# A change to a kernel

A Trainium2 kernel in raw Bass. Each change is traced through the code before it is run; then its result is given, and at the end why.

## The inputs

From the reference program:

~~~python
kernel_name = 'mk_perceiver_d1_seqx_r4_97f606'
~~~

The reference program's inputs, by name, type and shape:

~~~text
x: float32 [1, 128, 256]
ctx_1024: float32 [1, 12544, 256]
L0_xattn_Wq: float32 [256, 256]
L0_xattn_bq: float32 [256]
L0_xattn_Wk: float32 [256, 256]
L0_xattn_bk: float32 [256]
L0_xattn_Wv: float32 [256, 256]
L0_xattn_bv: float32 [256]
L0_xattn_Wo: float32 [256, 256]
L0_xattn_bo: float32 [256]
L0_attn_in_proj_w: float32 [1024, 256]
L0_attn_in_proj_b: float32 [1024]
L0_attn_conv_w: float32 [512, 1, 4]
L0_attn_conv_b: float32 [512]
L0_attn_dt_w: float32 [512, 512]
L0_attn_dt_b: float32 [512]
L0_attn_b_w: float32 [512, 512]
L0_attn_c_w: float32 [512, 512]
L0_attn_A_log: float32 [512]
L0_attn_D_param: float32 [512]
L0_attn_out_w: float32 [256, 512]
L0_attn_out_b: float32 [256]
L0_ffn_W_exp: float32 [256, 1024]
L0_ffn_b_exp: float32 [1024]
L0_ffn_up_weights: float32 [10, 512, 2, 2]
L0_ffn_up_bias: float32 [1024]
L0_ffn_down_weights: float32 [10, 512, 2, 2]
L0_ffn_W_con: float32 [1024, 256]
L0_ffn_b_con: float32 [256]
L0_ffn_down_bias: float32 [256]
~~~

## The kernel

This version passes the check below. Parts that the changes do not touch are left out, as marked.

~~~python
from contextlib import ExitStack
import concourse.bass as bass
from concourse import mybir
F32 = mybir.dt.float32
F32R = mybir.dt.float32r
ALU = mybir.AluOpType
ACT = mybir.ActivationFunctionType
AX_X = mybir.AxisListType.X
P = 128
D = 256
DC = D // P
NQ = 128
NK = 12544
H = 16
DH = D // H
TK = 128
CT = 2
CK = TK * CT
NCH = NK // CK
GP = 4
VW = 32
STACK = 3
K_COPIES = 2 * GP
ONE_ROW = 32 * STACK
INNER = 512
IC = INNER // P
TAPS = 4
HID = 1024
HC = HID // P
STAGES = 10
LN_EPS = 1e-5
SUM_LIMIT = 1e30
WARM = (12, 20, 8, 10, 2)
assert NCH * CK == NK and NCH % 2 == 1 and H * DH == D and 4 * 32 == P
def perceiver_block(nc: bass.Bass, A):
    with ExitStack() as ctx:
        def sb(name, shape, dt=F32):
            return ctx.enter_context(nc.sbuf_tensor(name, shape, dt))
        def pb(name, shape, dt=F32):
            return ctx.enter_context(nc.psum_tensor(name, shape, dt))
        def sem(name):
            return ctx.enter_context(nc.semaphore(name))
        ident = sb("ident", [P, P])
        side = sb("side", [P, 2])
        x_tok = sb("x_tok", [P, D])
# ... lines 46 to 52 left out
        wv = sb("wv", [P, DC, D])
# ... lines 54 to 56 left out
        wv_hi = sb("wv_hi", [P, DC, D], F32R)
        wv_lo = sb("wv_lo", [P, DC, D], F32R)
# ... lines 59 to 63 left out
        q_hi = sb("q_hi", [P, 2, 2, NQ], F32R)
        q_lo = sb("q_lo", [P, 2, 2, NQ], F32R)
        q_stack = sb("q_stack", [P, 2, GP, 2, NQ], F32R)
# ... lines 67 to 69 left out
        k_hi = [sb(f"k_hi{i}", [P, 2, CK], F32R) for i in range(2)]
# ... lines 71 to 73 left out
        mx = sb("mx", [P, H])
# ... lines 75 to 81 left out
        ok = sb("ok", [P, H])
# ... lines 83 to 115 left out
        down_y = [sb(f"down_y{i}", [P, HID]) for i in range(2)]
        prod = [sb(f"prod{i}", [P, HID]) for i in range(2)]
        stage_w = [sb(f"stage_w{i}", [P, 2, HID]) for i in range(2)]
        e_con = [t[:, :, :, :].rearrange("p t h c -> p (t h c)").rearrange("p (m d) -> p m d", d=D) for t in v_sb]
# ... lines 120 to 123 left out
        acc = pb("acc", [P, 4, NQ])
        scores = [pb(f"scores{i}", [P, 2 * 512]) for i in range(2)]
        k_ps = [pb(f"k_ps{i}", [P, 2, CK]) for i in range(2)]
        v_ps = pb("v_ps", [P, CT, D])
        mixer_w_in = sem("mixer_w_in")
        x_in, consts_in, wq_in, wk_in, wv_in, wo_in, mixer_in, ffn_in = (sem(n) for n in (
            "x_in", "consts_in", "wq_in", "wk_in", "wv_in", "wo_in", "mixer_in", "ffn_in"))
        raw_in = [sem("raw_in0"), sem("raw_in1")]
        stacked = [sem("stacked0"), sem("stacked1")]
        wk_split, wv_split = sem("wk_split"), sem("wv_split")
        split_hi, split = sem("split_hi"), sem("split")
        k_done, v_done = sem("k_done"), sem("v_done")
        k_hi_done, k_lo_done = sem("k_hi_done"), sem("k_lo_done")
        v_ready = sem("v_ready")
        scored, exped, weighed = sem("scored"), sem("exped"), sem("weighed")
        pool_const = sem("pool_const")
        xn_ready, xn_turned, xn_T_ready = sem("xn_ready"), sem("xn_turned"), sem("xn_T_ready")
        var_ready, std_ready = sem("var_ready"), sem("std_ready")
        q_done, q_ready, q_stacked = sem("q_done"), sem("q_ready"), sem("q_stacked")
        max_scored, max_read, max_turned, shift_ready, shift_in = (sem(n) for n in (
            "max_scored", "max_read", "max_turned", "shift_ready", "shift_in"))
        acc_copied, acc_turned, attn_ready, attn_turned, attn_T_ready, wo_done, x1_ready = (sem(n) for n in (
            "acc_copied", "acc_turned", "attn_ready", "attn_turned", "attn_T_ready", "wo_done", "x1_ready"))
        in_done_x, in_done_z, halved, conv_ready, conv_tanhed, z_tanhed, u_ready = (sem(n) for n in (
            "in_done_x", "in_done_z", "halved", "conv_ready", "conv_tanhed", "z_tanhed", "u_ready"))
        dt_done, b_done, c_done, dt_abs, dt_log, dt_arg, decay_ready, b_ready, c_ready, neg_a_ready = (
            sem(n) for n in ("dt_done", "b_done", "c_done", "dt_abs", "dt_log", "dt_arg", "decay_ready",
                             "b_ready", "c_ready", "neg_a_ready"))
        y_ready, out_proj_done, h_done, h_ready, gelu_ready, con_done, y_out_ready, out_written = (
            sem(n) for n in ("y_ready", "out_proj_done", "h_done", "h_ready", "gelu_ready", "con_done",
                             "y_out_ready", "out_written"))
        stage_in = [sem("stage_in0"), sem("stage_in1")]
        ok_ready, ok_turned, ok_known = sem("ok_ready"), sem("ok_turned"), sem("ok_known")
        (g_raw, g_hi, g_split, g_k, g_k_hi, g_k_copied, g_k_lo, g_scored, g_read, g_v, g_v_ready, g_exped,
         g_weighed, g_turned, g_shift, g_shift_in, g_zeroed, g_acc_copied, g_acc_turned, g_attn,
         g_attn_turned, g_attn_T, g_wo_done, g_maxed) = (sem("g_" + n) for n in (
             "raw", "hi", "split", "k", "k_hi", "k_copied", "k_lo", "scored", "read", "v", "v_ready", "exped",
             "weighed", "turned", "shift", "shift_in", "zeroed", "acc_copied", "acc_turned", "attn",
             "attn_turned", "attn_T", "wo_done", "maxed"))
        g_step = sem("g_step")
# ... lines 164 to 166 left out
        butterflies_done = sem("butterflies_done")
        e_turned, e_copied = sem("e_turned"), sem("e_copied")
        dve_step, act_step = sem("dve_step"), sem("act_step")
        def row_on_all(name):
            return A[name].partition_broadcast(P)
        def per_channel(tile, n, width):
            return tile[:, 0:n].unsqueeze(2).broadcast_to([P, n, width])
        block = ctx.enter_context(nc.Block())
        LAST = NCH - 1
        class Chunk:
            def __init__(self, c, par, nth, number=None):
                self.c, self.par, self.nth, self.number = c, par, nth, number
            def later(self, n):
                return Chunk(self.c + n, (self.par + n) % 2, self.nth + (n + self.par) // 2,
                             None if self.number is None else self.number + n)
            def has(self, n):
                return self.number is None or self.number + n <= LAST
        def peeled(c):
            return Chunk(c, c % 2, c // 2 + 1, c)
        def over_chunks(eng, step):
            step(peeled(0))
            with eng.Fori(0, (NCH - 5) // 2) as n:
                step(Chunk(2 * n + 1, 1, n + 1))
                step(Chunk(2 * n + 2, 0, n + 2))
            for c in range(NCH - 4, NCH):
                step(peeled(c))
        def wait_from(eng, s, value, k, first):
            if k.number is None or k.number >= first:
                eng.wait_ge(s, value)
        def unless_ok(eng, general):
            eng.wait_ge(ok_known, 1)
            good = eng.value_load(ok_flag[0:1, 0:1], min_val=0, max_val=1)
            with eng.If(good == 0):
                general()
            with eng.Else():
                eng.nop()
        @block.sync
        def _(sp):
            def load_context(k):
                wait_from(sp, split, k.c - 1, k, 2)
                sp.dma_start(raw[k.par][:, :, :],
                             A["ctx"][bass.ds(k.c, 1), :, :, :].rearrange("c p k n -> (c p) k n")
                             ).then_inc(raw_in[k.par], 16)
            def copy_k_hi(par, copied):
                for r in range(2):
                    for j in range(GP):
                        sp.dma_start(k_stack[par][32 * r:32 * r + 32, :, j, :].bitcast(F32),
                                     k_hi[par][32 * j:32 * j + 32, :, :].bitcast(F32)).then_inc(copied, 16)
            def load_shift(landed):
                sp.dma_start(q_stack[ONE_ROW:ONE_ROW + 1, :, :, :, :].rearrange("o g j s q -> o (g j s q)")
                             .bitcast(F32), neg_max[:, :].bitcast(F32)).then_inc(landed, 16)
            def stack_k(k):
                sp.wait_ge(k_hi_done, k.c + 1)
                wait_from(sp, scored, 4 * k.c - 4, k, 2)
                copy_k_hi(k.par, stacked[k.par])
            sp.dma_start(x_tok[:, :], A["x"][0]).then_inc(x_in, 16)
            sp.dma_start(ident[:, :], A["ident"]).then_inc(consts_in, 16)
            sp.dma_start(wk[:, :, :], A["wk"]).then_inc(wk_in, 16)
            load_context(peeled(0))
            sp.dma_start(bk[:, :], A["bk"]).then_inc(wk_in, 16)
            sp.dma_start(side[:, :], A["side"]).then_inc(consts_in, 16)
            sp.dma_start(wq[:, :, :], A["wq"]).then_inc(wq_in, 16)
            sp.dma_start(bq[:, :], A["bq"]).then_inc(wq_in, 16)
            load_context(peeled(1))
            sp.dma_start(wv[:, :, :], A["wv"]).then_inc(wv_in, 16)
            for t in range(CT):
                sp.dma_start(bv2[:, t, :], row_on_all("bv")).then_inc(wv_in, 16)
            stack_k(peeled(0))
            sp.wait_ge(q_ready, 4)
            for r, part in enumerate((q_hi, q_lo, q_hi)):
                for j in range(GP):
                    sp.dma_start(q_stack[32 * r:32 * r + 32, :, j, :, :].bitcast(F32),
                                 part[32 * j:32 * j + 32, :, :, :].bitcast(F32)).then_inc(q_stacked, 16)
            load_context(peeled(2))
            load_context(peeled(3))
            stack_k(peeled(1))
            sp.dma_start(wo[:, :, :], A["wo"]).then_inc(wo_in, 16)
            sp.dma_start(bo[:, :], row_on_all("bo")).then_inc(wo_in, 16)
            sp.wait_ge(pool_const, 1)
            sp.wait_ge(shift_ready, 1)
            load_shift(shift_in)
            def load_late():
                for to, name in ((in_w, "in_w"), (conv_w, "conv_w")):
                    sp.dma_start(to[:, :, :], A[name]).then_inc(mixer_in, 16)
                for to, name in ((in_b, "in_b"), (conv_b, "conv_b"), (dt_b, "dt_b"), (a_log, "a_log"),
                                 (d_par, "d_par")):
                    sp.dma_start(to[:, :], A[name]).then_inc(mixer_in, 16)
                for to, name in ((dt_w, "dt_w"), (b_w, "b_w"), (c_w, "c_w"), (out_w, "out_w")):
                    sp.dma_start(to[:, :, :], A[name]).then_inc(mixer_w_in, 16)
                sp.dma_start(out_b[:, :], row_on_all("out_b")).then_inc(mixer_w_in, 16)
                sp.dma_start(up_bias[:, :], A["up_bias"]).then_inc(ffn_in, 16)
                sp.dma_start(out_bias[:, 0, :], row_on_all("b_con")).then_inc(ffn_in, 16)
                sp.dma_start(out_bias[:, 1, :], row_on_all("down_bias")).then_inc(ffn_in, 16)
            def step(k):
                if k.has(4):
                    load_context(k.later(4))
                if k.has(2):
                    stack_k(k.later(2))
                if k.number == LAST - 2:
                    load_late()
            over_chunks(sp, step)
            def general():
                def load(n):
                    sp.dma_start(raw[0][:, :, :],
                                 A["ctx"][bass.ds(n, 1), :, :, :].rearrange("c p k n -> (c p) k n")
                                 ).then_inc(g_raw, 16)
                def sweep(before):
                    load(0)
                    with sp.Fori(0, NCH - 1) as n:
                        sp.wait_ge(g_k_hi, n + (before + 1))
                        copy_k_hi(0, g_k_copied)
                        load(n + 1)
                    sp.wait_ge(g_k_hi, before + NCH)
                    copy_k_hi(0, g_k_copied)
# ... lines 281 to 289 left out
        def _(pe):
            def times_wk(par):
                terms = ((wk_hi, c_hi), (wk_lo, c_hi), (wk_hi, c_lo))
                for g in range(2):
                    n = 0
                    for w, c in terms:
                        for kc in range(DC):
                            last = pe.matmul(k_ps[par][:, g, :], w[:, kc, g * P:(g + 1) * P],
                                             c[par][:, kc, :], start=(n == 0), stop=(n == 5))
                            n += 1
                return last
            def project_k(k):
                pe.wait_ge(split, k.c + 1)
                wait_from(pe, k_lo_done, k.c - 1, k, 2)
                times_wk(k.par).then_inc(k_done, 1)
            def times_wv(par):
                terms = ((c_hi, wv_hi), (c_hi, wv_lo), (c_lo, wv_hi))
                for t in range(CT):
                    n = 0
                    for c, w in terms:
                        for kc in range(DC):
                            last = pe.matmul(v_ps[:, t, :], c[par][:, kc, t * TK:(t + 1) * TK],
                                             w[:, kc, :], start=(n == 0), stop=(n == 5))
                            n += 1
                return last
            def project_v(k):
                pe.wait_ge(split, k.c + 1)
                wait_from(pe, v_ready, k.c, k, 1)
                times_wv(k.par).then_inc(v_done, 1)
            def times_q(par, i):
                t, g = i // 2, i % 2
                for j in range(GP):
                    last = pe.matmul(scores[i % 2][:, j * 2 * NQ:(j + 1) * 2 * NQ],
                                     k_stack[par][:, g, j, t * TK:(t + 1) * TK],
                                     q_stack[:, g, j, :, :], start=True, stop=True)
                return last
            def score(k, i):
                if i == 0:
                    pe.wait_ge(stacked[k.par], 16 * K_COPIES * k.nth)
                    pe.wait_ge(k_lo_done, k.c + 1)
                times_q(k.par, i).then_inc(scored, 1)
            def times_probs(par, i, begin=False):
                t, g = i // 2, i % 2
                for h in range(8):
                    last = pe.matmul(acc[32 * (h % 4):32 * (h % 4) + VW, 2 * g + h // 4, :],
                                     v_sb[par][:, t, 8 * g + h, :], probs[i][:, h, :],
                                     start=(begin and h < 4), stop=False, skip_group_check=True)
                return last
            def weigh(k, i, begin=False):
                times_probs(k.par, i, begin).then_inc(weighed, 1)
            def scores_by_query(b):
                for i in range(4):
                    g, j, s = b // 2, 2 * (b % 2) + i // 2, i % 2
                    last = pe.matmul(scores[b % 2][:, i * CK:(i + 1) * CK], q_stack[0:ONE_ROW, g, j, s, :],
                                     k_stack[0][0:ONE_ROW, g, j, :], start=True, stop=True)
                return last
            def out_attention(copied, turned, ready, a_turned, a_ready, done, between=lambda: None):
                pe.wait_ge(copied, 1)
                for b in range(4):
                    last = pe.transpose(scores[0][:, b * P:(b + 1) * P], acc_sb[:, b, :], ident[:, :])
                last.then_inc(turned, 1)
                pe.wait_ge(ready, 1)
                for kc in range(DC):
                    last = pe.transpose(scores[1][:, kc * NQ:(kc + 1) * NQ], attn[:, kc * P:(kc + 1) * P],
                                        ident[:, :])
                last.then_inc(a_turned, 1)
                between()
                pe.wait_ge(a_ready, 1)
                pe.wait_ge(wo_in, 32)
                for kc in range(DC):
                    last = pe.matmul(v_ps[:, 0, :], attn_T[:, kc, :], wo[:, kc, :],
                                     start=(kc == 0), stop=(kc == DC - 1))
                last.then_inc(done, 1)
            pe.wait_ge(consts_in, 32)
            def keep_warm(n):
                for _ in range(n):
                    pe.matmul(acc[:, :, :].rearrange("p a q -> p (a q)"), wk_hi[:, 0, 0:P],
                              k_stack[0][:, 0, 0:2, :].rearrange("p j n -> p (j n)"), start=True, stop=True)
            def turn_normed(nth, to):
                pe.wait_ge(xn_ready, nth)
                for kc in range(DC):
                    last = pe.transpose(to[:, kc * NQ:(kc + 1) * NQ], xn_tok[:, kc * P:(kc + 1) * P],
                                        ident[:, :])
                last.then_inc(xn_turned, 1)
                pe.wait_ge(xn_T_ready, nth)
            turn_normed(1, scores[0])
            pe.wait_ge(wk_split, 1)
            project_k(peeled(0))
            pe.wait_ge(wq_in, 32)
            for g in range(2):
                for kc in range(DC):
                    last = pe.matmul(scores[1][:, g * NQ:(g + 1) * NQ], wq[:, kc, g * P:(g + 1) * P],
                                     xn_T[:, kc, :], start=(kc == 0), stop=(kc == DC - 1))
            last.then_inc(q_done, 1)
            pe.wait_ge(wv_split, 1)
            project_v(peeled(0))
            project_k(peeled(1))
            pe.wait_ge(q_stacked, 16 * STACK * GP)
            pe.wait_ge(stacked[0], 16 * K_COPIES)
            pe.wait_ge(k_lo_done, 1)
            for b in range(4):
                if b >= 2:
                    pe.wait_ge(max_read, b - 1)
                scores_by_query(b).then_inc(max_scored, 1)
            pe.wait_ge(max_read, 4)
            pe.transpose(acc[0:H, 0, :], mx[:, :], ident[:, :]).then_inc(max_turned, 1)
            pe.wait_ge(shift_in, 16)
            pe.wait_ge(pool_const, 1)
            def step(k):
                if k.has(1):
                    project_v(k.later(1))
                for i in range(4):
                    if k.number != 0 or i >= 2:
                        pe.wait_ge(exped, 4 * k.c + i - 1)
                    score(k, i)
                    if i < 2:
                        if k.number != 0:
                            weigh(k.later(1), i + 2)
                    else:
                        if i == 2:
                            pe.wait_ge(v_ready, k.c + 1)
                        weigh(k, i - 2, begin=(k.number == 0 and i == 2))
                    if i == 1 and k.has(2):
                        project_k(k.later(2))
            over_chunks(pe, step)
            for i in (2, 3):
                pe.wait_ge(exped, 4 * LAST + i + 1)
                weigh(peeled(LAST), i)
            def turn_ok():
                pe.wait_ge(ok_ready, 1)
                pe.transpose(scores[1][0:1, 512:512 + P], ok_row[:, :], ident[:, :]).then_inc(ok_turned, 1)
            out_attention(acc_copied, acc_turned, attn_ready, attn_turned, attn_T_ready, wo_done, turn_ok)
            def general():
                with pe.Fori(0, NCH) as n:
                    pe.wait_ge(g_split, n + 1)
                    times_wk(0).then_inc(g_k, 1)
                    pe.wait_ge(g_k_copied, 16 * K_COPIES * n + 16 * K_COPIES)
                    pe.wait_ge(g_k_lo, n + 1)
                    for b in range(4):
                        if b >= 2:
                            pe.wait_ge(g_read, 4 * n + (b - 1))
                        scores_by_query(b).then_inc(g_scored, 1)
                pe.wait_ge(g_read, 4 * NCH)
                pe.transpose(acc[0:H, 0, :], mx[:, :], ident[:, :]).then_inc(g_turned, 1)
                pe.wait_ge(g_shift_in, 16)
                pe.wait_ge(g_zeroed, 1)
                with pe.Fori(0, NCH) as n:
                    pe.wait_ge(g_split, n + (NCH + 1))
                    times_wk(0).then_inc(g_k, 1)
                    times_wv(0).then_inc(g_v, 1)
                    pe.wait_ge(g_k_copied, 16 * K_COPIES * n + 16 * K_COPIES * (NCH + 1))
                    pe.wait_ge(g_k_lo, n + (NCH + 1))
                    pe.wait_ge(g_v_ready, n + 1)
                    for i in range(4):
                        times_q(0, i).then_inc(g_scored, 1)
                        pe.wait_ge(g_exped, 4 * n + (i + 1))
                        times_probs(0, i).then_inc(g_weighed, 1)
                out_attention(g_acc_copied, g_acc_turned, g_attn, g_attn_turned, g_attn_T, g_wo_done)
            unless_ok(pe, general)
            keep_warm(WARM[0])
            turn_normed(2, scores[1])
            pe.wait_ge(mixer_in, 16 * 7)
            for e in range(2 * IC):
                for kc in range(DC):
                    last = pe.matmul(scores[0][:, e * NQ:(e + 1) * NQ], in_w[:, kc, e * P:(e + 1) * P],
                                     xn_T[:, kc, :], start=(kc == 0), stop=(kc == DC - 1))
                if e == IC - 1:
                    last.then_inc(in_done_x, 1)
            last.then_inc(in_done_z, 1)
            pe.wait_ge(butterflies_done, 1)
            for b in range(4):
                if b >= 2:
                    pe.wait_ge(e_copied, b - 1)
                for i in range(4):
                    m, s = 2 * b + i // 2, i % 2
                    last = pe.transpose(k_ps[b % 2][:, i // 2, s * P:(s + 1) * P],
                                        down_y[s][:, m * P:(m + 1) * P], ident[:, :])
                last.then_inc(e_turned, 1)
            keep_warm(WARM[1])
            pe.wait_ge(mixer_w_in, 16 * 5)
            for w, to, done in ((dt_w, scores[1][:, 0:512], dt_done), (b_w, scores[1][:, 512:1024], b_done),
                                (c_w, v_ps[:, :, :].rearrange("p t n -> p (t n)"), c_done)):
                for kc in range(IC):
                    pe.wait_ge(u_ready, kc // 2 + 1)
                    for e in range(IC):
                        last = pe.matmul(to[:, e * NQ:(e + 1) * NQ], w[:, kc, e * P:(e + 1) * P], u[:, kc, :],
                                         start=(kc == 0 and e == 0), stop=(kc == IC - 1),
                                         skip_group_check=True)
                last.then_inc(done, 1)
            keep_warm(WARM[2])
            for kc in range(IC):
                pe.wait_ge(y_ready, kc // 2 + 1)
                last = pe.matmul(k_ps[0][:, 0, :], y_mix[:, kc, :], out_w[:, kc, :],
                                 start=(kc == 0), stop=(kc == IC - 1))
            last.then_inc(out_proj_done, 1)
            keep_warm(WARM[3])
            turn_normed(3, scores[1])
            for m in range(HC):
# ... lines 488 to 490 left out
                if m % 4 == 3:
                    last.then_inc(h_done, 1)
            pe.wait_ge(e_copied, 4)
            keep_warm(WARM[4])
            for m in range(HC):
# ... lines 496 to 500 left out
        def _(act):
            def round_k(par):
                for g in range(2):
                    last = act.activation(k_hi[par][:, g, :], k_ps[par][:, g, :], ACT.Identity,
                                          bias=bk[:, g:g + 1])
                return last
            def k_high(k):
                act.wait_ge(k_done, k.c + 1)
                wait_from(act, stacked[k.par], 16 * K_COPIES * (k.nth - 1), k, 2)
                round_k(k.par).then_inc(k_hi_done, 1)
            def exp_scores(i):
                return act.activation(probs[i][:, :, :].rearrange("p h q -> p (h q)"), scores[i % 2][:, :],
                                      ACT.Exp, scale=DH ** -0.5)
            def negate_maxima():
                return act.activation(neg_max[:, :], acc[0:H, 0, :], ACT.Copy, scale=-1.0)
            def root(nth):
                act.wait_ge(var_ready, nth)
                act.activation(std[:, :], var[:, :], ACT.Sqrt).then_inc(std_ready, 1)
            root(1)
            act.wait_ge(wk_in, 32)
            k_high(peeled(0))
            k_high(peeled(1))
            act.wait_ge(max_turned, 1)
            negate_maxima().then_inc(shift_ready, 1)
            def step(k):
                for i in range(4):
                    act.wait_ge(scored, 4 * k.c + i + 1)
                    if k.number != 0:
                        act.wait_ge(weighed, 4 * k.c + i - 3)
                    exp_scores(i).then_inc(exped, 1)
                    if i == 1 and k.has(2):
                        k_high(k.later(2))
            over_chunks(act, step)
            act.wait_ge(weighed, 4 * NCH)
            act.activation(acc_sb[:, :, :], acc[:, :, :], ACT.Copy).then_inc(acc_copied, 1)
            def general():
                with act.Fori(0, NCH) as n:
# ... lines 538 to 541 left out
                with act.Fori(0, NCH) as n:
                    act.wait_ge(g_k, n + (NCH + 1))
                    round_k(0).then_inc(g_k_hi, 1)
                    for i in range(4):
                        act.wait_ge(g_scored, 4 * n + (4 * NCH + i + 1))
                        exp_scores(i).then_inc(g_exped, 1)
                act.wait_ge(g_weighed, 4 * NCH)
                act.activation(acc_sb[:, :, :], acc[:, :, :], ACT.Copy).then_inc(g_acc_copied, 1)
            unless_ok(act, general)
            root(2)
            act.wait_ge(mixer_in, 16 * 7)
            act.activation(half_in_b[:, :], in_b[:, IC:2 * IC], ACT.Copy, scale=0.5).then_inc(halved, 1)
            act.activation(half_conv_w[:, :, :], conv_w[:, :, :], ACT.Copy, scale=0.5).then_inc(halved, 1)
            act.activation(half_conv_b[:, :], conv_b[:, :], ACT.Copy, scale=0.5).then_inc(halved, 1)
            act.activation(neg_a[:, :], a_log[:, :], ACT.Exp).then_inc(act_step, 1)
            act.wait_ge(act_step, 1)
            act.activation(neg_a[:, :], neg_a[:, :], ACT.Copy, scale=-1.0).then_inc(neg_a_ready, 1)
            for half in range(2):
                act.wait_ge(conv_ready, half + 1)
                act.activation(c_tanh[:, 2 * half:2 * half + 2, :], conv[:, 2 * half:2 * half + 2, :],
                               ACT.Tanh).then_inc(conv_tanhed, 1)
            act.wait_ge(in_done_z, 1)
            act.wait_ge(halved, 1)
            for e in range(IC):
                last = act.activation(z_tanh[:, e, :], scores[0][:, (IC + e) * NQ:(IC + e + 1) * NQ], ACT.Tanh,
                                      scale=0.5, bias=half_in_b[:, e:e + 1])
            last.then_inc(z_tanhed, 1)
            for b in range(4):
                act.wait_ge(e_turned, b + 1)
                act.activation(e_con[b // 2][:, 2 * (b % 2):2 * (b % 2) + 2, :], k_ps[b % 2][:, :, :],
                               ACT.Copy).then_inc(e_copied, 1)
            act.wait_ge(dt_abs, 1)
            act.activation(dt_e[:, :, :], dt_a[:, :, :], ACT.Exp, scale=-1.0).then_inc(act_step, 1)
            act.wait_ge(act_step, 2)
            act.activation(dt_e[:, :, :], dt_e[:, :, :], ACT.Ln, bias=1.0).then_inc(dt_log, 1)
            act.wait_ge(dt_arg, 1)
            act.activation(decay[:, :, :], dt_x[:, :, :], ACT.Exp).then_inc(decay_ready, 1)
            act.wait_ge(b_done, 1)
            act.activation(b_t[:, :, :].rearrange("p e n -> p (e n)"), scores[1][:, 512:1024],
                           ACT.Tanh).then_inc(b_ready, 1)
            act.wait_ge(c_done, 1)
# ... lines 583 to 590 left out
        def _(dve):
            steps = {dve_step: 0, g_step: 0}
            def chain(ins, step=dve_step):
                steps[step] += 1
                ins.then_inc(step, 1)
                dve.wait_ge(step, steps[step])
            def split_weights(hi, lo, w):
                chain(dve.tensor_copy(hi[:, :, :], w[:, :, :]))
                return dve.tensor_tensor(lo[:, :, :], w[:, :, :], hi[:, :, :], ALU.subtract)
            def high_context(par):
                return dve.tensor_copy(c_hi[par][:, :, :], raw[par][:, :, :])
            def low_context(par):
                return dve.tensor_tensor(c_lo[par][:, :, :], raw[par][:, :, :], c_hi[par][:, :, :],
                                         ALU.subtract)
            def split_context(k):
                dve.wait_ge(raw_in[k.par], 16 * k.nth)
                if k.number is None or k.number >= 2:
                    dve.wait_ge(k_done, k.c - 1)
                    dve.wait_ge(v_done, k.c - 1)
                high_context(k.par).then_inc(split_hi, 1)
                dve.wait_ge(split_hi, k.c + 1)
                low_context(k.par).then_inc(split, 1)
            def rest_of_k(par):
                for g in range(2):
                    for j in range(GP):
                        pair = slice(32 * j, 32 * j + 32)
                        last = dve.scalar_tensor_tensor(
                            out=k_stack[par][64:96, g, j, :], in0=k_ps[par][pair, g, :],
                            scalar=bk[pair, g:g + 1], in1=k_hi[par][pair, g, :],
                            op0=ALU.add, op1=ALU.subtract)
                return last
            def k_low(k):
                dve.wait_ge(k_hi_done, k.c + 1)
                wait_from(dve, scored, 4 * k.c - 4, k, 2)
                rest_of_k(k.par).then_inc(k_lo_done, 1)
            def add_bv(par):
                return dve.tensor_tensor(v_sb[par][:, :, :, 0:DH].rearrange("p t h d -> p (t h) d"),
                                         v_ps[:, :, :].rearrange("p t (h d) -> p (t h) d", d=DH),
                                         bv2[:, :, :].rearrange("p t (h d) -> p (t h) d", d=DH), ALU.add)
            def v_out(k):
                dve.wait_ge(v_done, k.c + 1)
                wait_from(dve, weighed, 4 * k.c - 4, k, 2)
                add_bv(k.par).then_inc(v_ready, 1)
            def chunk_maxima(b, to):
                return dve.tensor_reduce(to[:, 4 * b:4 * b + 4],
                                         scores[b % 2][:, :].rearrange("p (h n) -> p h n", h=4), AX_X, ALU.max)
            def layer_norm(src, nth, ps, between=lambda: None):
                chain(dve.bn_stats(stats[:, :], src[:, :]))
                chain(dve.bn_aggr(mv[:, :], stats[:, :]))
                dve.tensor_scalar(var[:, :], mv[:, 1:2], LN_EPS, None, ALU.add).then_inc(var_ready, 1)
                dve.wait_ge(std_ready, nth)
                chain(dve.reciprocal(rstd[:, :], std[:, :]))
                chain(dve.scalar_tensor_tensor(out=newton[:, :], in0=rstd[:, :], scalar=var[:, 0:1],
                                               in1=rstd[:, :], op0=ALU.mult, op1=ALU.mult))
                chain(dve.tensor_scalar(newton[:, :], newton[:, :], -0.5, 1.5, ALU.mult, ALU.add))
                chain(dve.tensor_tensor(rstd[:, :], rstd[:, :], newton[:, :], ALU.mult))
                dve.tensor_scalar(xn_tok[:, :], src[:, :], mv[:, 0:1], rstd[:, 0:1],
                                  ALU.subtract, ALU.mult).then_inc(xn_ready, 1)
                between()
                dve.wait_ge(xn_turned, nth)
                dve.tensor_copy(xn_T[:, :, :], ps[:, 0:DC * NQ].rearrange("p (k n) -> p k n", k=DC)
                                ).then_inc(xn_T_ready, 1)
            def first_splits():
                dve.wait_ge(wk_in, 32)
                split_weights(wk_hi, wk_lo, wk).then_inc(wk_split, 1)
                split_context(peeled(0))
            dve.wait_ge(x_in, 16)
            layer_norm(x_tok, 1, scores[0], first_splits)
            k_low(peeled(0))
            dve.wait_ge(q_done, 1)
            dve.wait_ge(consts_in, 32)
            dve.wait_ge(wq_in, 32)
            for g in range(2):
                chain(dve.tensor_scalar(q_T[:, g, :], scores[1][:, g * NQ:(g + 1) * NQ], bq[:, g:g + 1],
                                        None, ALU.add))
            for s in range(2):
                dve.tensor_scalar(q_hi[:, :, s, :], q_T[:, :, :], side[:, s:s + 1], None,
                                  ALU.mult).then_inc(q_ready, 1)
            dve.wait_ge(q_ready, 2)
            for s in range(2):
                dve.scalar_tensor_tensor(out=q_lo[:, :, s, :], in0=q_T[:, :, :], scalar=side[:, s:s + 1],
                                         in1=q_hi[:, :, s, :], op0=ALU.mult,
                                         op1=ALU.subtract).then_inc(q_ready, 1)
            dve.wait_ge(wv_in, 48)
            split_weights(wv_hi, wv_lo, wv).then_inc(wv_split, 1)
            split_context(peeled(1))
            k_low(peeled(1))
            v_out(peeled(0))
            for b in range(4):
                dve.wait_ge(max_scored, b + 1)
                chunk_maxima(b, mx).then_inc(max_read, 1)
            split_context(peeled(2))
            def step(k):
                if k.has(1):
                    v_out(k.later(1))
                if k.has(3):
                    split_context(k.later(3))
                if k.has(2):
                    k_low(k.later(2))
            over_chunks(dve, step)
            dve.wait_ge(b_half, 1)
            dve.transpose(up_b_T[:, :], up_b[:, :]).then_inc(b_turned, 1)
            dve.wait_ge(wo_in, 32)
            chain(dve.tensor_tensor(x_bo[:, :], x_tok[:, :], bo[:, :], ALU.add))
            heads = scores[0][:, 0:512].rearrange("p (h c) -> p h c", c=VW)
            def out_attention(turned, ready, a_turned, a_ready, done, step, between=lambda: None):
                dve.wait_ge(turned, 1)
                chain(dve.reciprocal(r_sum[:, :], heads[:, :, DH]), step)
                dve.tensor_tensor(attn[:, :].rearrange("p (h d) -> p h d", d=DH), heads[:, :, 0:DH],
                                  per_channel(r_sum, H, DH), ALU.mult).then_inc(ready, 1)
                between()
                dve.wait_ge(a_turned, 1)
                dve.tensor_copy(attn_T[:, :, :], scores[1][:, 0:DC * NQ].rearrange("p (k n) -> p k n", k=DC)
                                ).then_inc(a_ready, 1)
                dve.wait_ge(done, 1)
                chain(dve.tensor_tensor(x1[:, :], x_bo[:, :], v_ps[:, 0, :], ALU.add), step)
            def check_sums():
                chain(dve.tensor_scalar(ok[:, :], heads[:, :, DH], SUM_LIMIT, None, ALU.is_le))
                dve.tensor_reduce(ok_row[:, :], ok[:, :], AX_X, ALU.min).then_inc(ok_ready, 1)
                dve.wait_ge(ok_turned, 1)
                chain(dve.tensor_reduce(ok_all[:, :], scores[1][0:1, 512:512 + P], AX_X, ALU.min))
                dve.tensor_copy(ok_flag[:, :], ok_all[:, :]).then_inc(ok_known, 1)
            out_attention(acc_turned, attn_ready, attn_turned, attn_T_ready, wo_done, dve_step, check_sums)
            def general():
                def split_next(nth):
                    dve.wait_ge(g_raw, 16 * nth)
                    high_context(0).then_inc(g_hi, 1)
                    dve.wait_ge(g_hi, nth)
                    low_context(0).then_inc(g_split, 1)
                with dve.Fori(0, NCH) as n:
                    split_next(n + 1)
                    dve.wait_ge(g_k_hi, n + 1)
                    rest_of_k(0).then_inc(g_k_lo, 1)
                    for b in range(4):
                        dve.wait_ge(g_scored, 4 * n + (b + 1))
                        chunk_maxima(b, ok).then_inc(g_maxed, 1)
                        dve.wait_ge(g_maxed, 4 * n + (b + 1))
                        dve.tensor_tensor(mx[:, 4 * b:4 * b + 4], mx[:, 4 * b:4 * b + 4],
                                          ok[:, 4 * b:4 * b + 4], ALU.max).then_inc(g_read, 1)
                dve.wait_ge(g_shift, 1)
                dve.memset(acc[:, :, :], 0.0).then_inc(g_zeroed, 1)
# ... lines 732 to 741 left out
            dve.wait_ge(mixer_in, 16 * 7)
            dve.wait_ge(pool_const, 1)
            dve.wait_ge(halved, 3)
            dve.wait_ge(in_done_x, 1)
# ... lines 746 to 764 left out
            for half, es in enumerate(halves):
                dve.wait_ge(conv_tanhed, half + 1)
                dve.scalar_tensor_tensor(out=u[:, es, :], in0=c_tanh[:, es, :], scalar=1.0,
                                         in1=conv[:, es, :], op0=ALU.add, op1=ALU.mult).then_inc(u_ready, 1)
            dve.wait_ge(mixer_w_in, 16 * 5)
            chain(dve.tensor_tensor(x2[:, :], x1[:, :], out_b[:, :], ALU.add))
# ... lines 771 to 777 left out
            dve.scalar_tensor_tensor(out=dt_a[:, :, :], in0=dt_x[:, :, :], scalar=-1.0, in1=dt_x[:, :, :],
                                     op0=ALU.mult, op1=ALU.max).then_inc(dt_abs, 1)
            chain(dve.tensor_tensor(d_u[:, :, :], d_u[:, :, :], gate[:, :, :], ALU.mult))
            dve.wait_ge(dt_log, 1)
# ... lines 782 to 785 left out
            dve.scalar_tensor_tensor(out=dt_x[:, :, :], in0=dt_x[:, :, :], scalar=1e-4,
                                     in1=per_channel(neg_a, IC, NQ), op0=ALU.add,
                                     op1=ALU.mult).then_inc(dt_arg, 1)
            dve.wait_ge(b_ready, 1)
            chain(dve.tensor_tensor(b_t[:, :, :], b_t[:, :, :], u[:, :, :], ALU.mult))
# ... lines 791 to 818 left out
            dve.wait_ge(con_done, 1)
            dve.tensor_tensor(y_out[:, :], x2[:, :], k_ps[1][:, 0, :], ALU.add).then_inc(y_out_ready, 1)
        @block.gpsimd
        def _(pool):
            steps = [0]
            def chain(ins):
                steps[0] += 1
                ins.then_inc(butterfly, 1)
                pool.wait_ge(butterfly, steps[0])
# ... lines 828 to 833 left out
            for t in v_sb:
                chain(pool.memset(t[:, :, :, DH:DH + 1], 1.0))
                chain(pool.memset(t[:, :, :, DH + 1:VW], 0.0))
            pool.memset(xb[:, :, 0:TAPS - 1], 0.0).then_inc(pool_const, 1)
            pool.wait_ge(pool_const, 1)
            for i in range(2):
                pool.dma_start(up_y[i][:, :], A["w_exp"][i]).then_inc(rows_in, 16)
                pool.dma_start(down_y[i][:, :], A["w_con"][i]).then_inc(rows_in, 16)
            pool.dma_start(up_b[:, :], A["b_exp"]).then_inc(rows_in, 16)
            pool.dma_start(up_bw[:, :, :, :], A["up_wb"]).then_inc(rows_in, 16)
# ... lines 844 to 860 left out
            def load_stage(n):
                name, row, _, _ = plan[n]
                pool.dma_start(stage_w[n % 2][:, :, :].rearrange("p a n -> p (a n)"),
                               A[name][row].partition_broadcast(P)).then_inc(stage_in[n % 2], 16)
# ... lines 865 to 867 left out
            for n, (_, _, s, slabs) in enumerate(plan):
# ... lines 869 to 871 left out
                for y in slabs:
# ... lines 873 to 879 left out
                    if n == len(plan) - 1 and y is slabs[-1]:
                        last.then_inc(butterflies_done, 1)
                        pool.wait_ge(butterflies_done, 1)
                    else:
                        chain(last)
# ... lines 885 to 890 left out
def kernel(**inputs):
# ... lines 892 to 895 left out
    at, mix, ffn = "L0_xattn_", "L0_attn_", "L0_ffn_"
    def rows(w):
        return np.ascontiguousarray(w.reshape(-1, P, w.shape[1]).transpose(1, 0, 2))
    def cols(b):
        return np.ascontiguousarray(b.reshape(-1, P).T)
    def stages(w, down):
        out = []
        for s in range(STAGES):
            v = w[s].reshape(HID // 2 ** (s + 1), 2 ** s, 2, 2)
            v = v.transpose(3, 0, 2, 1) if down else v.transpose(2, 0, 3, 1)
            out.append(v.reshape(2 * HID))
        return np.stack(out[::-1] if down else out)
    def bias_stages(w):
        rows_of = stages(w, False).reshape(STAGES, 2, 32, 32)
        low, high = rows_of[:5].transpose(2, 0, 1, 3), rows_of[5:].transpose(3, 0, 1, 2)
        return np.ascontiguousarray(np.concatenate([low, high], 1))
# ... lines 912 to 936 left out
    A = {k: nc.dram_tensor(k + "_dram", a.shape, F32, kind="ExternalInput").ap() for k, a in arrays.items()}
    A["out"] = nc.dram_tensor("out_dram", (1, NQ, D), F32, kind="ExternalOutput").ap()
# ... lines 939 to 942 left out
~~~

## The check

Each version is built for the chip and then run in the instruction-level simulator with its race detector on. The run must end, and the outputs must be finite and agree with the reference within bounds. A version can fail by a data race, a semaphore race, a deadlock, NaN or inf, wrong values, a read of memory that it has not written, or a refusal by the build. The simulator fills memory that was never written with NaN and refuses most reads of bytes that still belong to an earlier tile. The race detector takes semaphore waits and drains, with what follows from them, as order. Queue order serves between TensorE's matmuls and transposes, except in the row-tile case below; on another engine it does not order a compute instruction's write after an earlier compute instruction's read, whatever the distance. It also counts as data races, when nothing orders them, two engines on one PSUM bank and 32-partition quadrant, reads included; two matmuls from different row tiles of one tiling mode into one bank and quadrant; and two Pool instructions in which different Q7 cores both read or both write the same 16 partitions, the cores being counted from each operand's start partition. A wait on an engine's compute instruction covers its earlier compute instructions. Most reads of SBUF or PSUM bytes last written under another tensor's name are refused, padding included.

## Change 1, to the kernel above

~~~diff
--- before.py
+++ after.py
@@ -30,6 +30,8 @@
 STAGES = 10
 LN_EPS = 1e-5
 SUM_LIMIT = 1e30
+SUM_LEAST = 1e-10
+LOWEST = -3e38
 WARM = (12, 20, 8, 10, 2)
 assert NCH * CK == NK and NCH % 2 == 1 and H * DH == D and 4 * 32 == P
 def perceiver_block(nc: bass.Bass, A):
@@ -139,7 +141,8 @@
         pool_const = sem("pool_const")
         xn_ready, xn_turned, xn_T_ready = sem("xn_ready"), sem("xn_turned"), sem("xn_T_ready")
         var_ready, std_ready = sem("var_ready"), sem("std_ready")
-        q_done, q_ready, q_stacked = sem("q_done"), sem("q_ready"), sem("q_stacked")
+        q_done, q_ready = sem("q_done"), sem("q_ready")
+        q_hi_stacked, q_lo_stacked = sem("q_hi_stacked"), sem("q_lo_stacked")
         max_scored, max_read, max_turned, shift_ready, shift_in = (sem(n) for n in (
             "max_scored", "max_read", "max_turned", "shift_ready", "shift_in"))
         acc_copied, acc_turned, attn_ready, attn_turned, attn_T_ready, wo_done, x1_ready = (sem(n) for n in (
@@ -231,20 +234,19 @@
             sp.dma_start(wv[:, :, :], A["wv"]).then_inc(wv_in, 16)
             for t in range(CT):
                 sp.dma_start(bv2[:, t, :], row_on_all("bv")).then_inc(wv_in, 16)
+            load_context(peeled(2))
             stack_k(peeled(0))
             sp.wait_ge(q_ready, 4)
-            for r, part in enumerate((q_hi, q_lo, q_hi)):
-                for j in range(GP):
-                    sp.dma_start(q_stack[32 * r:32 * r + 32, :, j, :, :].bitcast(F32),
-                                 part[32 * j:32 * j + 32, :, :, :].bitcast(F32)).then_inc(q_stacked, 16)
-            load_context(peeled(2))
+            for j in range(GP):
+                sp.dma_start(q_stack[32:64, :, j, :, :].bitcast(F32),
+                             q_lo[32 * j:32 * j + 32, :, :, :].bitcast(F32)).then_inc(q_lo_stacked, 16)
+            sp.wait_ge(pool_const, 1)
+            sp.wait_ge(shift_ready, 1)
+            load_shift(shift_in)
             load_context(peeled(3))
             stack_k(peeled(1))
             sp.dma_start(wo[:, :, :], A["wo"]).then_inc(wo_in, 16)
             sp.dma_start(bo[:, :], row_on_all("bo")).then_inc(wo_in, 16)
-            sp.wait_ge(pool_const, 1)
-            sp.wait_ge(shift_ready, 1)
-            load_shift(shift_in)
             def load_late():
                 for to, name in ((in_w, "in_w"), (conv_w, "conv_w")):
                     sp.dma_start(to[:, :, :], A[name]).then_inc(mixer_in, 16)
@@ -381,36 +383,42 @@
                     last = pe.matmul(scores[1][:, g * NQ:(g + 1) * NQ], wq[:, kc, g * P:(g + 1) * P],
                                      xn_T[:, kc, :], start=(kc == 0), stop=(kc == DC - 1))
             last.then_inc(q_done, 1)
+            pe.wait_ge(k_hi_done, 1)
+            pe.wait_ge(q_ready, 2)
+            for j in range(GP):
+                pair = slice(32 * j, 32 * j + 32)
+                for g in range(2):
+                    for s in range(2):
+                        at = 512 * (j % 2) + (2 * g + s) * TK
+                        last = pe.matmul(scores[j // 2][:, at:at + TK], q_hi[pair, g, s, :],
+                                         k_hi[0][pair, g, 0:TK], start=True, stop=True)
+                last.then_inc(max_scored, 1)
             pe.wait_ge(wv_split, 1)
             project_v(peeled(0))
             project_k(peeled(1))
-            pe.wait_ge(q_stacked, 16 * STACK * GP)
-            pe.wait_ge(stacked[0], 16 * K_COPIES)
-            pe.wait_ge(k_lo_done, 1)
-            for b in range(4):
-                if b >= 2:
-                    pe.wait_ge(max_read, b - 1)
-                scores_by_query(b).then_inc(max_scored, 1)
-            pe.wait_ge(max_read, 4)
+            pe.wait_ge(max_read, GP)
             pe.transpose(acc[0:H, 0, :], mx[:, :], ident[:, :]).then_inc(max_turned, 1)
+            pe.wait_ge(q_hi_stacked, 2 * GP)
+            pe.wait_ge(q_lo_stacked, 16 * GP)
             pe.wait_ge(shift_in, 16)
             pe.wait_ge(pool_const, 1)
             def step(k):
-                if k.has(1):
-                    project_v(k.later(1))
-                for i in range(4):
-                    if k.number != 0 or i >= 2:
-                        pe.wait_ge(exped, 4 * k.c + i - 1)
-                    score(k, i)
-                    if i < 2:
-                        if k.number != 0:
-                            weigh(k.later(1), i + 2)
-                    else:
-                        if i == 2:
-                            pe.wait_ge(v_ready, k.c + 1)
-                        weigh(k, i - 2, begin=(k.number == 0 and i == 2))
-                    if i == 1 and k.has(2):
+                for t in range(CT):
+                    for i in (2 * t, 2 * t + 1):
+                        if k.number != 0 or t > 0:
+                            pe.wait_ge(exped, 4 * k.c + i - 1)
+                        score(k, i)
+                    if t == 0 and k.number != 0:
+                        for i in (2, 3):
+                            weigh(k.later(1), i)
+                    if t == 1:
+                        pe.wait_ge(v_ready, k.c + 1)
+                        for i in (0, 1):
+                            weigh(k, i, begin=(k.number == 0 and i == 0))
+                    if t == 0 and k.has(2):
                         project_k(k.later(2))
+                    if t == 1 and k.has(1):
+                        project_v(k.later(1))
             over_chunks(pe, step)
             for i in (2, 3):
                 pe.wait_ge(exped, 4 * LAST + i + 1)
@@ -446,6 +454,15 @@
                         times_probs(0, i).then_inc(g_weighed, 1)
                 out_attention(g_acc_copied, g_acc_turned, g_attn, g_attn_turned, g_attn_T, g_wo_done)
             unless_ok(pe, general)
+            pe.wait_ge(butterflies_done, 1)
+            for b in range(4):
+                if b >= 2:
+                    pe.wait_ge(e_copied, b - 1)
+                for i in range(4):
+                    m, s = 2 * b + i // 2, i % 2
+                    last = pe.transpose(k_ps[b % 2][:, i // 2, s * P:(s + 1) * P],
+                                        down_y[s][:, m * P:(m + 1) * P], ident[:, :])
+                last.then_inc(e_turned, 1)
             keep_warm(WARM[0])
             turn_normed(2, scores[1])
             pe.wait_ge(mixer_in, 16 * 7)
@@ -456,15 +473,6 @@
                 if e == IC - 1:
                     last.then_inc(in_done_x, 1)
             last.then_inc(in_done_z, 1)
-            pe.wait_ge(butterflies_done, 1)
-            for b in range(4):
-                if b >= 2:
-                    pe.wait_ge(e_copied, b - 1)
-                for i in range(4):
-                    m, s = 2 * b + i // 2, i % 2
-                    last = pe.transpose(k_ps[b % 2][:, i // 2, s * P:(s + 1) * P],
-                                        down_y[s][:, m * P:(m + 1) * P], ident[:, :])
-                last.then_inc(e_turned, 1)
             keep_warm(WARM[1])
             pe.wait_ge(mixer_w_in, 16 * 5)
             for w, to, done in ((dt_w, scores[1][:, 0:512], dt_done), (b_w, scores[1][:, 512:1024], b_done),
@@ -519,9 +527,15 @@
             root(1)
             act.wait_ge(wk_in, 32)
             k_high(peeled(0))
-            k_high(peeled(1))
+            act.wait_ge(q_ready, 2)
+            act.wait_ge(pool_const, 1)
+            for r in (0, 2):
+                for j in range(GP):
+                    act.activation(q_stack[32 * r:32 * r + 32, :, j, :, :], q_hi[32 * j:32 * j + 32, :, :, :],
+                                   ACT.Copy).then_inc(q_hi_stacked, 1)
             act.wait_ge(max_turned, 1)
             negate_maxima().then_inc(shift_ready, 1)
+            k_high(peeled(1))
             def step(k):
                 for i in range(4):
                     act.wait_ge(scored, 4 * k.c + i + 1)
@@ -548,6 +562,10 @@
                 act.wait_ge(g_weighed, 4 * NCH)
                 act.activation(acc_sb[:, :, :], acc[:, :, :], ACT.Copy).then_inc(g_acc_copied, 1)
             unless_ok(act, general)
+            for b in range(4):
+                act.wait_ge(e_turned, b + 1)
+                act.activation(e_con[b // 2][:, 2 * (b % 2):2 * (b % 2) + 2, :], k_ps[b % 2][:, :, :],
+                               ACT.Copy).then_inc(e_copied, 1)
             root(2)
             act.wait_ge(mixer_in, 16 * 7)
             act.activation(half_in_b[:, :], in_b[:, IC:2 * IC], ACT.Copy, scale=0.5).then_inc(halved, 1)
@@ -566,10 +584,7 @@
                 last = act.activation(z_tanh[:, e, :], scores[0][:, (IC + e) * NQ:(IC + e + 1) * NQ], ACT.Tanh,
                                       scale=0.5, bias=half_in_b[:, e:e + 1])
             last.then_inc(z_tanhed, 1)
-            for b in range(4):
-                act.wait_ge(e_turned, b + 1)
-                act.activation(e_con[b // 2][:, 2 * (b % 2):2 * (b % 2) + 2, :], k_ps[b % 2][:, :, :],
-                               ACT.Copy).then_inc(e_copied, 1)
+            act.preload_act_table_set("natural_log_exp_and_others")
             act.wait_ge(dt_abs, 1)
             act.activation(dt_e[:, :, :], dt_a[:, :, :], ACT.Exp, scale=-1.0).then_inc(act_step, 1)
             act.wait_ge(act_step, 2)
@@ -656,7 +671,9 @@
                 split_context(peeled(0))
             dve.wait_ge(x_in, 16)
             layer_norm(x_tok, 1, scores[0], first_splits)
-            k_low(peeled(0))
+            dve.wait_ge(wv_in, 48)
+            split_weights(wv_hi, wv_lo, wv).then_inc(wv_split, 1)
+            split_context(peeled(1))
             dve.wait_ge(q_done, 1)
             dve.wait_ge(consts_in, 32)
             dve.wait_ge(wq_in, 32)
@@ -671,22 +688,23 @@
                 dve.scalar_tensor_tensor(out=q_lo[:, :, s, :], in0=q_T[:, :, :], scalar=side[:, s:s + 1],
                                          in1=q_hi[:, :, s, :], op0=ALU.mult,
                                          op1=ALU.subtract).then_inc(q_ready, 1)
-            dve.wait_ge(wv_in, 48)
-            split_weights(wv_hi, wv_lo, wv).then_inc(wv_split, 1)
-            split_context(peeled(1))
+            for j in range(GP):
+                dve.wait_ge(max_scored, j + 1)
+                dve.tensor_reduce(mx[:, :].rearrange("p (g j s) -> p j g s", g=2, j=GP)[:, j, :, :],
+                                  scores[j // 2][:, 512 * (j % 2):512 * (j % 2) + 512]
+                                  .rearrange("p (g s n) -> p g s n", g=2, s=2),
+                                  AX_X, ALU.max).then_inc(max_read, 1)
+            k_low(peeled(0))
+            v_out(peeled(0))
+            split_context(peeled(2))
             k_low(peeled(1))
-            v_out(peeled(0))
-            for b in range(4):
-                dve.wait_ge(max_scored, b + 1)
-                chunk_maxima(b, mx).then_inc(max_read, 1)
-            split_context(peeled(2))
             def step(k):
+                if k.has(2):
+                    k_low(k.later(2))
+                if k.has(3):
+                    split_context(k.later(3))
                 if k.has(1):
                     v_out(k.later(1))
-                if k.has(3):
-                    split_context(k.later(3))
-                if k.has(2):
-                    k_low(k.later(2))
             over_chunks(dve, step)
             dve.wait_ge(b_half, 1)
             dve.transpose(up_b_T[:, :], up_b[:, :]).then_inc(b_turned, 1)
@@ -706,6 +724,8 @@
                 chain(dve.tensor_tensor(x1[:, :], x_bo[:, :], v_ps[:, 0, :], ALU.add), step)
             def check_sums():
                 chain(dve.tensor_scalar(ok[:, :], heads[:, :, DH], SUM_LIMIT, None, ALU.is_le))
+                chain(dve.scalar_tensor_tensor(out=ok[:, :], in0=heads[:, :, DH], scalar=SUM_LEAST,
+                                               in1=ok[:, :], op0=ALU.is_ge, op1=ALU.mult))
                 dve.tensor_reduce(ok_row[:, :], ok[:, :], AX_X, ALU.min).then_inc(ok_ready, 1)
                 dve.wait_ge(ok_turned, 1)
                 chain(dve.tensor_reduce(ok_all[:, :], scores[1][0:1, 512:512 + P], AX_X, ALU.min))
@@ -717,6 +737,7 @@
                     high_context(0).then_inc(g_hi, 1)
                     dve.wait_ge(g_hi, nth)
                     low_context(0).then_inc(g_split, 1)
+                chain(dve.memset(mx[:, :], LOWEST), g_step)
                 with dve.Fori(0, NCH) as n:
                     split_next(n + 1)
                     dve.wait_ge(g_k_hi, n + 1)
~~~

### Trace

1. Hunks in order.
- Constants `SUM_LEAST`, `LOWEST`.
- `q_stacked` becomes `q_hi_stacked` and `q_lo_stacked`.
- SP: `load_context(2)` moves ahead of `stack_k(0)`; only `q_lo` goes by DMA to `q_stack[32:64]`; `load_shift` moves ahead of `load_context(3)`.
- PE prologue: 16 new K=32 matmuls from `q_hi`, `k_hi[0]` into `scores[0]`, `scores[1]`; new waits on `k_hi_done`, `q_ready`, both stacked semaphores.
- PE `step`: scores in pairs, `project_v(k+1)` last.
- PE: the `down_y` transposes into `k_ps` move ahead of `keep_warm(WARM[0])`.
- ACT: eight copies `q_hi` to `q_stack` rows 0:32, 64:96; `k_high(1)` moves after `negate_maxima`.
- ACT: `e_con` copies move ahead of `root(2)`; a table preload is added.
- DVE prologue reordered; four new reduces into `mx`; `step` reordered.
- DVE: lower bound in `check_sums`; memset of `mx` in `general`.

2. SP prologue, cycle check. `load_context(2)` waits `split >= 1`, given in `first_splits`, which needs `wk_in` and `raw_in[0]`, both issued earlier. DVE's earlier `wait_ge(wv_in, 48)` and `split_context(1)` need `wv`, two `bv2` and context 1, all issued before that SP wait. `shift_ready` needs `max_turned`, then `max_read >= 4`, `project_v(0)` and `project_k(1)`; none needs a DMA behind SP's wait. `load_context(3)` waits `split >= 2`, given early. No cycle forms here.

3. New matmuls, shapes and banks. `q_hi[pair, g, s, :]` is [32, 128], `k_hi[0][pair, g, 0:TK]` is [32, 128], the output [128, 128] fp32. Both operands start at partition 32j, so j selects a row tile at 0, 32, 64, 96, the positions the Trainium skill, "TensorE: Matmul & The Clock Gate", names. `scores` is [P, 1024] fp32, two banks each. j=0 writes `scores[0]` 0:512, j=1 `scores[0]` 512:1024, j=2 `scores[1]` 0:512, j=3 `scores[1]` 512:1024. Do two row tiles share a bank? Each j has its own, and the four matmuls of one j share one row tile. Each is a single `start=True` matmul on its own columns, so cleared bits lose no data. `q_hi` is written by DVE (`q_ready >= 2`), `k_hi[0]` by ACT (`k_hi_done >= 1`); both are waited for.

4. Earlier readers of those banks. DVE's `xn_T` copy reads `scores[0]` and is covered by `xn_T_ready`. DVE's `q_T` ops read `scores[1][:, 0:256]` and precede `q_hi`, so `pe.wait_ge(q_ready, 2)` covers them. That wait also follows `q_done`, so the full-array Q matmuls are complete before j=2 writes their bank. The reduce for j waits `max_scored >= j + 1` and reads only bank j while PE writes another. The next `scores` write follows `max_read >= 4`. `project_v(0)` and `project_k(1)` write other banks.

5. Layout of `mx`. The view `(g j s)` puts column 8g + 2j + s. The old form had column 4b + i with b = 2g + j//2, i = 2(j%2) + s, which is the same number, and `load_shift` flattens `(g j s q)` alike. All 16 columns are written. The shift now comes from 128 keys and high parts only; any shift cancels in the division by the sum, and both limits in `check_sums` route extremes to `general`, where `mx` restarts from `LOWEST`.

6. `q_stack` writers. ACT writes rows 0:32 and 64:96, the DMAs rows 32:64, `load_shift` row 96: disjoint. ACT and SP both wait `pool_const` or only touch rows already DMA-written in the old form; the Pool lines that may set `q_stack` are left out. The `q_lo` DMAs follow `q_ready >= 4` without `pool_const`, on the same rows and under the same wait as before. PE waits 8 and 64, the full counts. ACT writes an F32R SBUF operand, as `round_k` does with `k_hi`, between 32-aligned partitions; whether ACT may shift quadrants the Trainium skill does not say, and this stays a build risk.

7. Removed waits. `q_stacked`, `stacked[0]` and `k_lo_done` left the PE prologue; `score(0, 0)` waits the last two itself.

8. Chunk 0. PE: `score(0,0..1)`, then `project_k(2)` waits `split >= 3`, `k_lo_done >= 1`. DVE's `split_context(2)` waits `k_done, v_done >= 1`; met. ACT's `k_high(1)` precedes its loop and needs `k_done >= 2`, given before the transpose. DVE `k_low(1)` follows it. DVE step 0: `k_low(2)` waits `k_hi_done >= 3`, `scored >= 4`; `split_context(3)` waits `v_done >= 2`, given by `project_v(1)` at the end of PE step 0, which waits `v_ready >= 1` from the prologue. All are met.

9. Middle chunk k. PE's `wait_ge(v_ready, k + 1)` needs `v_out(k)`, last in DVE step k-1, after `k_low(k+1)` (`scored >= 4k`, `k_hi_done` from ACT step k-1) and `split_context(k+2)` (`v_done >= k + 1`, end of PE step k-1). `project_k(k+2)` needs that split and `k_low(k+1)`. Each of these needs points to step k-1 or earlier. `v_out(k)` waits `weighed >= 4k - 4`, chunk k-2 finished; it overwrites `v_sb` of that parity safely.

10. `probs` and `weighed`. The weigh order is unchanged: (k-1; 2, 3), then (k; 0, 1). `weigh(k-1, 3)` follows `exped >= 4k`; `weigh(k, 1)` follows `exped >= 4k + 2`. ACT's `exp(k, i)` waits `weighed >= 4k + i - 3`, exactly `weigh(k-1, i)`. For i = 2, 3 those are issued in t=0 of step k, for i = 0, 1 in step k-1. `begin` still marks the first weigh of chunk 0. The last chunk, 48, skips both projections and the tail weighs 2, 3, giving 196.

11. PSUM conflicts in the loop. `project_k(k+2)` writes `k_ps[par]` after `k_lo_done >= k + 1`, which covers ACT's read through `k_hi_done`. `project_v(k+1)` follows `v_ready >= k + 1`. Both close.

12. Moved transposes. Unless `general` runs, `k_ps` was last read by `k_low(48)`, covered by `score(48, 0)`. `e_con` aliases `v_sb`, last read by the weighs, which precede the transposes that raise `e_turned`. Can `butterflies_done` depend on later PE work? Pool's printed lines show DMAs and its own chain; the rest is left out. ACT's copies precede `root(2)`, and DVE's wait on `std_ready` holds nothing PE needs for b = 0..3. The `out_w` matmul into `k_ps[0]` needs order after copy b=2: `xn_ready >= 2` follows `std_ready`, which follows all four copies on ACT.

13. `check_sums` chains the new in-place op on both sides; it has one PSUM input. The `mx` memset follows the PE transpose through `ok_known`, and `chain` orders it before the loop; the later `g_step` users share the counter. `preload_act_table_set` is not described by the Trainium skill; the named set holds exp and ln.

14. No fault follows from the printed lines. The riskiest new access is the row-tiled matmul group, closed by `at = 512 * (j % 2) + ...` with `scores[j // 2]`, and by `pe.wait_ge(q_ready, 2)`. Remaining risks are a build refusal of the ACT quadrant copy, the F32R row tiles or the preload. The version is expected to pass.

Verdict before the run: it passes the check (chance of passing: 66 in 100).

### Result

The version passed the check.

## Why change 1 passed

A near version failed with a data race:

~~~text
PsumBankConflict: PSUM bank conflict (core 0): PE WRITE(scores0) and the earlier PE WRITE(scores0) both use PSUM bank 1, partitions 0-31, and nothing orders them: the earlier instruction is PE instruction #20 and engine PE is only synchronized with PE instructions through #18. PSUM collision: two Tensor Engine matmuls from different row tiles (stationary operands at SBUF partitions 0 and 32, tiling mode 32x128) write the same PSUM bank quadrant (partitions 0-127 and 0-127) without ordering. The PE array runs different row tiles of one tiling mode concurrently; on trn2 this is NRT error 1004 (PSUM_COLLISION) at 4 or more fp32 columns per matmul and silently wrong sums at 1-2 columns.
[cut]
~~~

From that version to this one:

~~~diff
--- before.py
+++ after.py
@@ -386,10 +386,10 @@
             pe.wait_ge(k_hi_done, 1)
             pe.wait_ge(q_ready, 2)
-            for g in range(2):
-                for j in range(GP):
-                    pair = slice(32 * j, 32 * j + 32)
+            for j in range(GP):
+                pair = slice(32 * j, 32 * j + 32)
+                for g in range(2):
                     for s in range(2):
-                        h = 2 * j + s
-                        last = pe.matmul(scores[g][:, h * TK:(h + 1) * TK], q_hi[pair, g, s, :],
+                        at = 512 * (j % 2) + (2 * g + s) * TK
+                        last = pe.matmul(scores[j // 2][:, at:at + TK], q_hi[pair, g, s, :],
                                          k_hi[0][pair, g, 0:TK], start=True, stop=True)
                 last.then_inc(max_scored, 1)
@@ -397,5 +397,5 @@
             project_v(peeled(0))
             project_k(peeled(1))
-            pe.wait_ge(max_read, 2)
+            pe.wait_ge(max_read, GP)
             pe.transpose(acc[0:H, 0, :], mx[:, :], ident[:, :]).then_inc(max_turned, 1)
             pe.wait_ge(q_hi_stacked, 2 * GP)
@@ -689,7 +689,9 @@
                                          in1=q_hi[:, :, s, :], op0=ALU.mult,
                                          op1=ALU.subtract).then_inc(q_ready, 1)
-            for g in range(2):
-                dve.wait_ge(max_scored, g + 1)
-                dve.tensor_reduce(mx[:, 8 * g:8 * g + 8], scores[g][:, :].rearrange("p (h n) -> p h n", h=8),
+            for j in range(GP):
+                dve.wait_ge(max_scored, j + 1)
+                dve.tensor_reduce(mx[:, :].rearrange("p (g j s) -> p j g s", g=2, j=GP)[:, j, :, :],
+                                  scores[j // 2][:, 512 * (j % 2):512 * (j % 2) + 512]
+                                  .rearrange("p (g s n) -> p g s n", g=2, s=2),
                                   AX_X, ALU.max).then_inc(max_read, 1)
             k_low(peeled(0))
~~~

The weak spot is the 16 new K=32 matmuls. Both operands come from `pair = slice(32 * j, 32 * j + 32)`, so each j is a different row tile, and each output spans 128 partitions. The rule comes from the Trainium skill, "PSUM — Partial Sum Buffer": different row tiles must not write one bank and quadrant at once. The message states the same rule.

`scores[j // 2]` with `at = 512 * (j % 2) + (2 * g + s) * TK` gives every j its own 512-column bank. The four matmuls in a bank share one row tile, where queue order serves. The new `tensor_reduce` reads bank j after `max_scored >= j + 1`.

The near version wrote `scores[g][:, h * TK:(h + 1) * TK]` with `h = 2 * j + s`. For g=0, j=0 filled columns 0:256 and j=1 filled 256:512, both in the first bank of `scores[0]`. That fits the message: `scores0`, bank 1, "stationary operands at SBUF partitions 0 and 32". The earlier write, #20, is likely j=0's last matmul. No wait stood between the two tiles. At 128 columns per matmul, the message gives error 1004 on trn2. Neither version was run on a chip.

The trace in hindsight. Step 3 decided it: one bank per row tile, the line the near version lacked.

Step 9 is false in "`project_k(k+2)` needs that split and `k_low(k+1)`". It waits `k_lo_done >= k + 1`, which `k_low(k)` raises, in DVE step k-2 for a middle chunk. The wait is met earlier than stated, so no cycle follows.

Step 6 rested on left-out Pool lines. Step 12 rested on those and on the unprinted second `layer_norm` call. Step 13 rested on unprinted `g_step` users.

The result settles the build doubts: the ACT copies across quadrants, the F32R row tiles and `preload_act_table_set` were accepted. Their behaviour on the chip is not run.

To carry over. When a change adds matmuls whose operands start at different 32-partition offsets, work out each output's PSUM bank by column. Two row tiles of one tiling mode may share a bank and quadrant only with a wait or an explicit drain between them.
